# Group-norm averaging matmuls in two of their places, and the shared loop driver of the first layer's main phase

A Trainium2 kernel in raw Bass, reviewed for correctness before it was run.

## The reference

~~~python
import numpy as np
import jax
import jax.numpy as jnp
def _softmax(x, axis=-1):
    return jax.nn.softmax(x, axis=axis)
def _gelu(x):
    return jax.nn.gelu(x, approximate=True)
def _silu(x):
    return jax.nn.silu(x)
def _sigmoid(x):
    return jax.nn.sigmoid(x)
def _layernorm(x, axis=-1, eps=1e-5):
    m = jnp.mean(x, axis=axis, keepdims=True)
    v = jnp.var(x, axis=axis, keepdims=True)
    return (x - m) / jnp.sqrt(v + eps)
def _scatter_add(tgt, idx, src, axis=0):
    return tgt.at[idx].add(src)
def _segment_sum(src, seg, n):
    return jax.ops.segment_sum(src, seg, n)
kernel_name = 'mk_conv_preact_d2_conv_nchw64_c01b0d'
def setup_inputs(seed: int = 0):
    np.random.seed(seed)
    _w = jnp.asarray
    def _rec_inputs():
        import jax
        import jax.numpy as jnp
        _gk = jax.random.key(seed)
        x = -0.0003929 + 0.9999 * jax.random.normal(jax.random.fold_in(_gk, 1), (4, 64, 256, 256), jnp.float32)
        return x
    x = _rec_inputs()
    def _L0_conv_setup():
        import jax, jax.numpy as jnp
        import numpy as np
        PATCH = 8
        def _to_patches(t):
            b, c, H, W = t.shape
            t = t.reshape(b, c, H // PATCH, PATCH, W // PATCH, PATCH)
            return t.transpose(0, 1, 2, 4, 3, 5)
        def _from_patches(t):
            b, c, h, w, p1, p2 = t.shape
            return t.transpose(0, 1, 2, 4, 3, 5).reshape(b, c, h * p1, w * p2)
        key = jax.random.key(seed)
        ks = jax.random.split(key, 8)
        dim = 64
        hid = dim * 6
        x = jax.random.normal(ks[0], (4, dim, 256, 256), dtype=jnp.float32)
        w_hidden = jax.random.normal(ks[1], (hid, dim), dtype=jnp.float32) * 0.05
        b_hidden = jax.random.normal(ks[2], (hid,), dtype=jnp.float32) * 0.02
        w_dw = jax.random.normal(ks[3], (hid, 3, 3), dtype=jnp.float32) * 0.1
        b_dw = jax.random.normal(ks[4], (hid,), dtype=jnp.float32) * 0.02
        w_proj = jax.random.normal(ks[5], (dim, dim * 2), dtype=jnp.float32) * 0.05
        b_proj = jax.random.normal(ks[6], (dim,), dtype=jnp.float32) * 0.02
        ln_w = jnp.ones((dim * 2,), dtype=jnp.float32)
        ln_b = jnp.zeros((dim * 2,), dtype=jnp.float32)
        return {'x': x, 'w_hidden': w_hidden, 'b_hidden': b_hidden, 'w_dw': w_dw, 'b_dw': b_dw, 'w_proj': w_proj, 'b_proj': b_proj, 'ln_w': ln_w, 'ln_b': ln_b}
    _L0_conv_all = _L0_conv_setup()
    _L0_conv_in = {k: v for k, v in _L0_conv_all.items() if k in ('w_hidden', 'b_hidden', 'w_dw', 'b_dw', 'w_proj', 'b_proj', 'ln_w', 'ln_b', )}
    del _L0_conv_all
    def _L1_conv_setup():
        import jax, jax.numpy as jnp
        import numpy as np
        BN_EPS = 1e-05
        def _involution(x, w_reduce, b_reduce, bn_gamma, bn_beta, w_span, b_span):
            B, C, H, W = x.shape
            xp = jnp.pad(x, ((0, 0), (0, 0), (1, 1), (1, 1)))
            patches = jnp.stack([xp[:, :, i:i + H, j:j + W] for i in range(3) for j in range(3)], axis=2)
            r = jnp.einsum('oc,bchw->bohw', w_reduce, x) + b_reduce[None, :, None, None]
            mu = r.mean(axis=(0, 2, 3), keepdims=True)
            var = r.var(axis=(0, 2, 3), keepdims=True)
            rn = (r - mu) * jax.lax.rsqrt(var + BN_EPS)
            rn = jax.nn.relu(rn * bn_gamma[None, :, None, None] + bn_beta[None, :, None, None])
            kern = jnp.einsum('kc,bchw->bkhw', w_span, rn) + b_span[None, :, None, None]
            return jnp.einsum('bkhw,bckhw->bchw', kern, patches)
        key = jax.random.key(seed)
        ks = jax.random.split(key, 4)
        B, C, H, W = (8, 64, 128, 128)
        return {'x': jax.random.normal(ks[0], (B, C, H, W), jnp.float32), 'w_reduce': jax.random.normal(ks[1], (C, C), jnp.float32) * 0.05, 'b_reduce': jnp.zeros((C,), jnp.float32), 'bn_gamma': jnp.ones((C,), jnp.float32), 'bn_beta': jnp.zeros((C,), jnp.float32), 'w_span': jax.random.normal(ks[2], (9, C), jnp.float32) * 0.05, 'b_span': jnp.zeros((9,), jnp.float32), 'w_conv2': jax.random.normal(ks[3], (C, C, 3, 3), jnp.float32) * 0.02, 'b_conv2': jnp.zeros((C,), jnp.float32)}
    _L1_conv_all = _L1_conv_setup()
    _L1_conv_in = {k: v for k, v in _L1_conv_all.items() if k in ('w_reduce', 'b_reduce', 'bn_gamma', 'bn_beta', 'w_span', 'b_span', 'w_conv2', 'b_conv2', )}
    del _L1_conv_all
    return {
        "x": x,
        "L0_conv_w_hidden": _L0_conv_in["w_hidden"],
        "L0_conv_b_hidden": _L0_conv_in["b_hidden"],
        "L0_conv_w_dw": _L0_conv_in["w_dw"],
        "L0_conv_b_dw": _L0_conv_in["b_dw"],
        "L0_conv_w_proj": _L0_conv_in["w_proj"],
        "L0_conv_b_proj": _L0_conv_in["b_proj"],
        "L0_conv_ln_w": _L0_conv_in["ln_w"],
        "L0_conv_ln_b": _L0_conv_in["ln_b"],
        "L1_conv_w_reduce": _L1_conv_in["w_reduce"],
        "L1_conv_b_reduce": _L1_conv_in["b_reduce"],
        "L1_conv_bn_gamma": _L1_conv_in["bn_gamma"],
        "L1_conv_bn_beta": _L1_conv_in["bn_beta"],
        "L1_conv_w_span": _L1_conv_in["w_span"],
        "L1_conv_b_span": _L1_conv_in["b_span"],
        "L1_conv_w_conv2": _L1_conv_in["w_conv2"],
        "L1_conv_b_conv2": _L1_conv_in["b_conv2"],
    }
def reference(x, L0_conv_w_hidden, L0_conv_b_hidden, L0_conv_w_dw, L0_conv_b_dw, L0_conv_w_proj, L0_conv_b_proj, L0_conv_ln_w, L0_conv_ln_b, L1_conv_w_reduce, L1_conv_b_reduce, L1_conv_bn_gamma, L1_conv_bn_beta, L1_conv_w_span, L1_conv_b_span, L1_conv_w_conv2, L1_conv_b_conv2):
    import jax
    import jax.numpy as jnp
    def _L0_conv_ref(x, w_hidden, b_hidden, w_dw, b_dw, w_proj, b_proj, ln_w, ln_b):
        import jax, jax.numpy as jnp
        import numpy as np
        PATCH = 8
        def _to_patches(t):
            b, c, H, W = t.shape
            t = t.reshape(b, c, H // PATCH, PATCH, W // PATCH, PATCH)
            return t.transpose(0, 1, 2, 4, 3, 5)
        def _from_patches(t):
            b, c, h, w, p1, p2 = t.shape
            return t.transpose(0, 1, 2, 4, 3, 5).reshape(b, c, h * p1, w * p2)
        hidden = jnp.einsum('bchw,oc->bohw', x, w_hidden) + b_hidden[None, :, None, None]
        hid = hidden.shape[1]
        hidden = jax.lax.conv_general_dilated(hidden, w_dw[:, None, :, :], window_strides=(1, 1), padding='SAME', feature_group_count=hid, dimension_numbers=('NCHW', 'OIHW', 'NCHW')) + b_dw[None, :, None, None]
        q, k, v = jnp.split(hidden, 3, axis=1)
        q_fft = jnp.fft.rfft2(_to_patches(q))
        k_fft = jnp.fft.rfft2(_to_patches(k))
        out = jnp.fft.irfft2(q_fft * k_fft, s=(PATCH, PATCH))
        out = _from_patches(out).astype(x.dtype)
        mu = jnp.mean(out, axis=1, keepdims=True)
        var = jnp.var(out, axis=1, keepdims=True)
        out = (out - mu) / jnp.sqrt(var + 1e-05) * ln_w[None, :, None, None] + ln_b[None, :, None, None]
        output = v * out
        return jnp.einsum('bchw,oc->bohw', output, w_proj) + b_proj[None, :, None, None]
    def _L1_conv_ref(x, w_reduce, b_reduce, bn_gamma, bn_beta, w_span, b_span, w_conv2, b_conv2):
        import jax, jax.numpy as jnp
        import numpy as np
        BN_EPS = 1e-05
        def _involution(x, w_reduce, b_reduce, bn_gamma, bn_beta, w_span, b_span):
            B, C, H, W = x.shape
            xp = jnp.pad(x, ((0, 0), (0, 0), (1, 1), (1, 1)))
            patches = jnp.stack([xp[:, :, i:i + H, j:j + W] for i in range(3) for j in range(3)], axis=2)
            r = jnp.einsum('oc,bchw->bohw', w_reduce, x) + b_reduce[None, :, None, None]
            mu = r.mean(axis=(0, 2, 3), keepdims=True)
            var = r.var(axis=(0, 2, 3), keepdims=True)
            rn = (r - mu) * jax.lax.rsqrt(var + BN_EPS)
            rn = jax.nn.relu(rn * bn_gamma[None, :, None, None] + bn_beta[None, :, None, None])
            kern = jnp.einsum('kc,bchw->bkhw', w_span, rn) + b_span[None, :, None, None]
            return jnp.einsum('bkhw,bckhw->bchw', kern, patches)
        z = jax.nn.softplus(_involution(x, w_reduce, b_reduce, bn_gamma, bn_beta, w_span, b_span))
        y = jax.lax.conv_general_dilated(z, w_conv2, window_strides=(1, 1), padding=((1, 1), (1, 1)))
        y = y + b_conv2[None, :, None, None]
        return jax.nn.softplus(y)
    def _gn(v, G=32, eps=1e-5):
        B_, C_, H_, W_ = v.shape
        g = v.reshape(B_, G, C_ // G, H_, W_)
        m = jnp.mean(g, axis=(2, 3, 4), keepdims=True)
        s = jnp.var(g, axis=(2, 3, 4), keepdims=True)
        return ((g - m) / jnp.sqrt(s + eps)).reshape(v.shape)
    def _ln_c(v, eps=1e-6):
        m = jnp.mean(v, axis=1, keepdims=True)
        s = jnp.var(v, axis=1, keepdims=True)
        return (v - m) / jnp.sqrt(s + eps)
    def _ln_t(v, eps=1e-5):
        m = jnp.mean(v, axis=-1, keepdims=True)
        s = jnp.var(v, axis=-1, keepdims=True)
        return (v - m) / jnp.sqrt(s + eps)
    def _to_tokens(v):
        B_, C_, H_, W_ = v.shape
        return v.reshape(B_, C_, H_ * W_).transpose(0, 2, 1)
    def _from_tokens(t, like):
        B_, C_, H_, W_ = like.shape
        return t.transpose(0, 2, 1).reshape(B_, C_, H_, W_)
    x = x + _L0_conv_ref(_gn(x), L0_conv_w_hidden, L0_conv_b_hidden, L0_conv_w_dw, L0_conv_b_dw, L0_conv_w_proj, L0_conv_b_proj, L0_conv_ln_w, L0_conv_ln_b)
    x = x + _L1_conv_ref(_gn(x), L1_conv_w_reduce, L1_conv_b_reduce, L1_conv_bn_gamma, L1_conv_bn_beta, L1_conv_w_span, L1_conv_b_span, L1_conv_w_conv2, L1_conv_b_conv2)
    return x
_drawn_inputs = setup_inputs
def setup_inputs(seed=0):
    import zlib
    import numpy as np
    out = dict(_drawn_inputs(seed))
    spreads = {'L0_conv_ln_w': (1.0, 0.6),
     'L0_conv_ln_b': (0.0, 0.8),
     'L1_conv_b_reduce': (0.0, 0.8),
     'L1_conv_bn_gamma': (1.0, 0.6),
     'L1_conv_bn_beta': (0.0, 0.8),
     'L1_conv_b_span': (0.0, 0.479),
     'L1_conv_b_conv2': (0.0, 0.1)}
    factors = {'L0_conv_b_hidden': 8.0, 'L0_conv_b_proj': 3.08}
    for name, (base, spread) in spreads.items():
        noise = np.random.default_rng([zlib.crc32(name.encode()), seed]).standard_normal(out[name].shape)
        drawn = base * np.exp(spread * noise) if base else spread * noise
        out[name] = jnp.asarray(drawn.astype(out[name].dtype))
    for name, factor in factors.items():
        out[name] = (out[name] * factor).astype(out[name].dtype)
    return out
~~~

## The kernel before

This version passed the check below.

Parts that the change does not touch are left out, as marked.

~~~python
from contextlib import ExitStack
import numpy as np
import concourse.bass as bass
from concourse import mybir
ALU = mybir.AluOpType
ACT = mybir.ActivationFunctionType
AX_X = mybir.AxisListType.X
F32 = mybir.dt.float32
F16 = mybir.dt.float16
BF16 = mybir.dt.bfloat16
EXP_AND_LN = 6
RMAX = bass.bass_isa.ReduceOp.max
P = 128
C = 64
W = 256
WP = W + 2
PATCH = 8
R = 8
KQ = 4 * C
KV = KQ + P
XTRA = 9
GN_EPS = 1e-5
LN_EPS = 1e-5
BN_EPS = 1e-5
WSCALE = 256.0
GCOL = 64
ORDER = [0, 2, 1, 3]
TAPS = [(dr, dc) for dr in (-1, 0, 1) for dc in (-1, 0, 1)]
def strips_of_layer1(strips):
    return (strips + 1 + 3) // 4 * 4
def build_program(nc, A, NI, S):
    NS = NI * S
    ROWS = NS * R
    NG = NS * 4
    NB = NS // 2
    N1 = strips_of_layer1(NS)
    Y1R = R * (N1 + 2) + 10
    y1 = nc.dram_tensor("y1_scratch", (C, Y1R, W), F32, kind="Internal").ap()
    v_rows = nc.dram_tensor("v_rows_scratch", (11, P), F32, kind="Internal").ap()
    k_stack = nc.dram_tensor("k_stack_scratch", (2, 4, 32, 3, 256), BF16, kind="Internal").ap()
    y1_by_parity = y1.rearrange("c (r two) w -> c two r w", two=2)
    out_by_parity = A["out"].rearrange("c (r two) w -> c two r w", two=2)
    with ExitStack() as ctx:
        def sb(name, shape, dt=F32):
            return ctx.enter_context(nc.sbuf_tensor(name, shape, dt))
        def sem(name):
            return ctx.enter_context(nc.semaphore(name))
        bank_pair = [ctx.enter_context(nc.psum_tensor(f"banks{i}", [P, 2, 512], F32)) for i in range(4)]
# ... lines 49 to 75 left out
        tab0 = sb("tab0", [P, NS + 2, 6])
        x_stats = sb("x_stats", [P, NB, 24])
        with ExitStack() as ph:
            def tsb(name, shape, dt=F32):
                return ph.enter_context(nc.sbuf_tensor(name, shape, dt))
# ... lines 81 to 99 left out
            loaded = ph.enter_context(nc.semaphore("weights_loaded"))
            step = ph.enter_context(nc.semaphore("weight_step"))
            maxed = ph.enter_context(nc.semaphore("weight_max"))
            zeroed = ph.enter_context(nc.semaphore("zeros_made"))
            stored = ph.enter_context(nc.semaphore("zeros_stored"))
            turned = ph.enter_context(nc.semaphore("v_rows_turned"))
            v_loaded = ph.enter_context(nc.semaphore("v_rows_loaded"))
            transforms_loaded = ph.enter_context(nc.semaphore("transforms_loaded"))
            v_cleared = ph.enter_context(nc.semaphore("v_rows_cleared"))
            blk = ph.enter_context(nc.Block())
            loads = [(wh[:, 0:KQ], "wh"), (w_dw[:, :, 0:KQ], "w_dw"), (bh[:, 0:KQ], "b_hidden_rows"),
                     (bdw[:, 0:KQ], "w_dw_rows"), (bd[:, 0:KQ], "b_dw_rows"),
                     (b_sel[:], "b_sel"), (ln_wb[:], "ln_wb"), (proj_w[:], "w_projT"),
                     (wh[0:C, KQ:KV], "v_hiddenT"), (wh[C:P, KQ:KV], "v_hiddenT"),
                     (mean_w[:], "mean_w"), (b_proj[:], "b_proj"), (y_shift[:], "conv_b"), (tab0[:], "tab0"), (pair_avg[:], "pair_avg"),
                     (tap_w[:], "v_vecs")]
            @blk.sync
            def _(sp):
                with nc.allow_non_contiguous_dma(reason="eleven short rows, once"):
                    sp.dma_start(v_rows.rearrange("k p -> p k"), A["v_vecs"]).then_inc(turned, 16)
                for dst, name in loads:
                    sp.dma_start(dst, A[name]).then_inc(loaded, 16)
                with nc.allow_non_contiguous_dma(reason="short rows of the transforms, once"):
                    for part in range(2):
                        for half in range(2):
# ... lines 125 to 167 left out
            def _(v):
# ... lines 169 to 239 left out
                then(v.tensor_copy(w_lo_one[C:P, 1, :], btap[C:P]))
        def group_norm_params(blk_sems, v, layer, mv, tmp, i0, i1, averages):
            step, asked, answered, count = blk_sems
            images = slice(i0, i1)
            def then(ins):
                count[0] += 1
# ... lines 246 to 251 left out
            v.tensor_copy(tmp[:, 2, :], mean).then_inc(asked, 1)
            v.wait_ge(answered, 1)
            then(v.tensor_copy(tmp[:, 0:2, :], averages[:, 0:2 * (i1 - i0)].rearrange("p (a i) -> p a i", a=2)))
            then(v.tensor_tensor(tmp[:, 2, :], tmp[:, 0, :], tmp[:, 0, :], ALU.mult))
            then(v.tensor_tensor(tmp[:, 2, :], tmp[:, 1, :], tmp[:, 2, :], ALU.subtract))
            v.tensor_scalar(tmp[:, 2, :], tmp[:, 2, :], 0.0, GN_EPS, ALU.max, ALU.add).then_inc(asked, 1)
            v.wait_ge(answered, 2)
            then(v.reciprocal(gn_scale[:, layer, images], tmp[:, 2, :]))
            then(v.scalar_tensor_tensor(gn_bias[:, layer, images], tmp[:, 0, :], -1.0, gn_scale[:, layer, images],
                                        ALU.mult, ALU.mult))
            return then
        def group_norm_root(act, asked, answered, tmp):
            act.wait_ge(asked, 2)
            act.activation(tmp[:, 2, :], tmp[:, 2, :], ACT.Sqrt).then_inc(answered, 1)
        IT = NB // NI
        LEAD = 2 if NI > 1 else 0
        with ExitStack() as ph:
            CH = 2 * R
            NC = (IT + LEAD) // 2
            NST = CH * W // 512
            xc = ph.enter_context(nc.sbuf_tensor("xc", [P, 2, CH * W], F32))
            mv = ph.enter_context(nc.sbuf_tensor("mv", [P, 1, 2], F32))
            tmp = ph.enter_context(nc.sbuf_tensor("tmp", [P, 3, 1], F32))
            loaded = [ph.enter_context(nc.semaphore(f"chunk_loaded{i}")) for i in range(2)]
            used = ph.enter_context(nc.semaphore("chunk_used"))
            step = ph.enter_context(nc.semaphore("gn0_step"))
            asked = ph.enter_context(nc.semaphore("gn0_asked"))
            answered = ph.enter_context(nc.semaphore("gn0_answered"))
            blk = ph.enter_context(nc.Block())
            @blk.sync
            def _(sp):
                for i in range(NC):
                    if i >= 2:
                        sp.wait_ge(used, i - 1)
                    for h in range(2):
                        row = 1 + 2 * CH * i + CH * h
                        sp.dma_start(xc[C * h:C * h + C, i % 2, :].rearrange("p (r w) -> p r w", w=W),
                                     A["x"][:, row:row + CH, :]).then_inc(loaded[i % 2], 16)
            @blk.vector
            def _(v):
                for i in range(NC):
                    v.wait_ge(loaded[i % 2], 32 * (i // 2 + 1))
                    for n in range(NST):
                        last = v.bn_stats(x_stats[:, 2 * i + n // 4, 6 * (n % 4):6 * (n % 4) + 6],
                                          xc[:, i % 2, 512 * n:512 * n + 512])
                    last.then_inc(used, 1)
                v.wait_ge(used, NC)
                v.bn_aggr(mv[:, 0, :], x_stats[:, 0:IT, :].rearrange("p a k -> p (a k)")).then_inc(step, 1)
                v.wait_ge(step, 1)
                then = group_norm_params((step, asked, answered, [1]), v, 0, mv, tmp, 0, 1, bank[0])
                for col, src in ((0, gn_scale), (1, gn_bias)):
                    then(v.tensor_copy(tab0[:, 0:S, col:col + 1], src[:, 0:1, 0:1].to_broadcast([P, S, 1])))
            @blk.scalar
            def _(act):
                group_norm_root(act, asked, answered, tmp)
            @blk.tensor
            def _(pe):
                pe.wait_ge(asked, 1)
                pe.matmul(bank[0][:, 0:2], pair_avg[:], tmp[:, 0:2, :].rearrange("p a i -> p (a i)"),
                          start=True, stop=True).then_inc(answered, 1)
        y_stats = sb("y_stats", [P, NS * 2, 6])
        with ExitStack() as ph:
            def tsb(name, shape, dt=F32):
                return ph.enter_context(nc.sbuf_tensor(name, shape, dt))
            def tsem(name):
                return ph.enter_context(nc.semaphore(name))
            SL = R + 3
            SLP = R + 4
            xr = [tsb(f"xr{b}", [P, SL, W]) for b in range(2)]
            x_res = [tsb(f"x_res{b}", [P, R, 2 * GCOL]) for b in range(2)]
            xn = tsb("xn", [P, W, SLP])
            hi_all = tsb("hi_all", [P, WP, SLP], F16)
            hl_all = tsb("hl_all", [P, WP, SLP], F16)
            hi_lo = [[tsb(f"hi_lo{b}_{d}", [P, WP, R], F16) for d in range(3)] for b in range(2)]
            hi_pair = [tsb(f"hi_pair{b}", [P, WP, R], F16) for b in range(2)]
            hi_ind = [tsb(f"hi_ind{b}", [P, WP, R], F16) for b in range(2)]
            hi_side = [tsb(f"hi_side{b}", [P, WP, R], F16) for b in range(2)]
            par = [tsb(f"par{b}", [P, 6]) for b in range(2)]
            ind = tsb("ind", [P, W, R], F16)
            qk = tsb("qk", [P, 4, KQ])
            q_re = tsb("q_re", [P, 512])
            q_im = tsb("q_im", [P, 512])
            k_swap = tsb("k_swap", [P, 512])
            u = tsb("u", [P, 512])
            u_im = tsb("u_im", [P, 512])
            u_mean = tsb("u_mean", [P, 4])
            v_s = [tsb(f"v_s{i}", [P, 512]) for i in range(4)]
            w_v = [tsb(f"w_v{i}", [P, 512]) for i in range(4)]
            sq = [tsb(f"sq{i}", [P, 512]) for i in range(2)]
            rs = tsb("rs", [P, 512])
            t_n = tsb("t_n", [P, 512])
            eps = tsb("eps", [P, 1])
            xs = tsb("xs", [P, R * W])
            mv = tsb("mv0", [P, 1, 2])
            tmp = tsb("tmp0", [P, 3, 1])
            g_root = tsb("root0", [P, 4])
# ... lines 348 to 366 left out
            k_freq = tsem("k_freq")
            k_swapped = tsem("k_swapped")
            q_copied = tsem("q_copied")
            q_im_ready = tsem("q_im_ready")
            k_read = tsem("k_read")
            u_made = tsem("u_made")
            u_step = tsem("u_step")
            u_summed = tsem("u_summed")
            means_ready = tsem("means_ready")
            u_ready = tsem("u_ready")
            inv_done = tsem("inv_done")
            sq_ready = tsem("sq_ready")
            w_ready = tsem("w_ready")
            var_done = tsem("var_done")
            log_ready = tsem("log0_ready")
            rs_ready = tsem("rs_ready")
            fin_done = tsem("fin_done")
            fin_read = tsem("fin_read")
            fin_step = tsem("fin_step")
            pair_ready = tsem("pair_ready")
            y_stored = [tsem(f"y_stored{b}") for b in range(2)]
            xs_loaded = tsem("xs_loaded")
            xs_read = tsem("xs_read")
            gn_step = tsem("gn0_next_step")
            gn_asked = tsem("gn0_next_asked")
            gn_answered = tsem("gn0_next_answered")
            blk = ph.enter_context(nc.Block())
            b_qk, b_f, b_v, b_y, b_o, b_var = (bank[0], bank[1]), (bank[2], bank[3]), bank[4], bank[5], bank[6], bank[7]
            freq = bank_pair[1][:].rearrange("p a (t c) -> p (a t) c", c=KQ)
            b_q, b_k = freq[:, :, 0:P], freq[:, :, P:KQ]
            by_block = lambda t: t.rearrange("p (g c) -> p g c", c=P)
            hidden_v = bank_pair[2][:].rearrange("p a n -> p (a n)")[:, 182:842].rearrange("p (c r) -> p c r", r=R + 2)
            by_column = lambda t: t.rearrange("p (c r) -> p c r", r=R)
            def run(eng, body, tail=None):
                body(0, True, NI > 1, None, False)
                start = 1
                for n in range(1, NI):
                    with eng.Fori(start, n * IT - 2) as i:
                        body(i, False, True, None, False)
                    with eng.Fori(n * IT - 2, n * IT - 1) as i:
                        body(i, False, n < NI - 1, n, False)
                    start = n * IT - 1
                with eng.Fori(start, NB - 1) as i:
                    body(i, False, False, None, False)
                with eng.Fori(NB - 1, NB) as i:
                    body(i, False, False, None, True)
                if tail:
                    tail()
            @blk.sync
            def _(sp):
                def load(row, b):
                    sp.dma_start(xr[b][0:C, 1:SL, :], A["x"][:, bass.ds(row, R + 2), :]).then_inc(x_loaded[b], 16)
                    sp.dma_start(xr[b][C:P, 0:SL - 1, :], A["x"][:, bass.ds(row, R + 2), :]).then_inc(x_loaded[b], 16)
                def load_res(row, b):
                    for h in range(2):
                        sp.dma_start(x_res[b][C * h:C * h + C],
                                     A["x"][:, bass.ds(row, R), 2 * GCOL * h:2 * GCOL * h + 2 * GCOL]).then_inc(res_loaded[b], 16)
                def store(row, b):
                    for h in range(2):
                        sp.dma_start(y1[:, bass.ds(row, R), 2 * GCOL * h:2 * GCOL * h + 2 * GCOL],
                                     ys[b][C * h:C * h + C]).then_inc(y_stored[b], 16)
                def load_stats(row):
                    for h in range(2):
                        sp.dma_start(xs[C * h:C * h + C].rearrange("p (r w) -> p r w", w=W),
                                     A["x"][:, bass.ds(row + R * h, R), :]).then_inc(xs_loaded, 16)
                def body(i, first, stats, image, last):
                    if stats:
                        row = (i + (IT + LEAD)) * (2 * R) + 1
                        if first:
                            load_stats(row)
                        else:
                            row, read = sp.snap(row), sp.snap(i + 0)
                            sp.wait_ge(xs_read, read)
                            load_stats(row)
                    for b in range(2):
                        if not (last and b == 1):
                            of, halves_before = i * 2 * R + (b + 2) * R, i * 4 + 2 * b + 2
                            if not first:
                                of, halves_before = sp.snap(of), sp.snap(halves_before)
                            sp.wait_ge(xn_made, halves_before)
# ... lines 447 to 456 left out
                for b in range(2):
                    load(R * b, b)
                    load_res(R * b + 1, b)
                run(sp, body)
                sp.wait_ge(pair_ready, 2 * NS)
                store(NS * R, 1)
# ... lines 463 to 467 left out
            def _(pool):
# ... lines 469 to 488 left out
                def less_mean(i, k):
                    pool.wait_ge(means_ready, i * 8 + k)
                    u4 = u[:].rearrange("p (t c) -> p t c", t=4)
                    nc.gpsimd.tensor_tensor(u4, u4, u_mean[:].unsqueeze(2).to_broadcast([P, 4, P]), ALU.subtract)\
                        .then_inc(u_ready, 1)
                def body(i, first, stats, image, last):
                    for k in range(8):
                        if k % 4 == 2:
# ... lines 497 to 504 left out
                def tail():
                    imaginary(NB, 0, True)
                    less_mean(NB, 0)
                pool.wait_ge(xn_masked, 1)
                for half in range(2):
                    low_parts(0, half)
                run(pool, body, tail)
            @blk.tensor
            def _(pe):
# ... lines 514 to 527 left out
                def conv_v(b, cg, before_last):
                    n = 0
                    def one(src, dc, w):
                        nonlocal n
                        px = src[:, GCOL * cg + dc + 1:GCOL * cg + dc + 1 + GCOL, :].rearrange("p c r -> p (c r)")
                        r = pe.matmul(b_v[:], w, px, start=n == 0, stop=n == 13)
                        n += 1
                        return r
# ... lines 536 to 542 left out
                def hidden(b, cg):
                    for h in range(2):
                        cols = slice(GCOL * cg + 33 * h, GCOL * cg + 33 * h + 33)
                        out = hidden_v[:, 33 * h:33 * h + 33]
                        pe.matmul(out[:, :, 0:R], hid_hi[:], hi_lo[b][0][:, cols, :], start=True, stop=False)
                        pe.matmul(out[:, :, R:R + 2], hid_hi[:], hi_lo[b][2][:, cols, R - 2:R], start=False, stop=False)
                        pe.matmul(out[:, :, 2:R + 2], hid_lo[:], hi_ind[b][:, cols, :], start=False, stop=False)
                        pe.matmul(out[:, :, 0:2], hid_lo_top[:], hi_pair[b][:, cols, 0:2], start=False, stop=False)
                        last = pe.matmul(out[:, :, 0:2], hid_bias_top[:], hi_ind[b][:, cols, 0:2], start=False, stop=True)
                    last.then_inc(v_hidden, 1)
                def project(i, k):
                    pe.wait_ge(log_ready, i * 4 + (k - 2) // 2)
                    pe.wait_ge(w_ready, i * 8 + (k - 2))
                    if not (k and isinstance(i, int) and i == NB):
                        pe.wait_ge(v_tapped, i * 32 + 8 * (k // 2))
                    for h in range(2):
                        pe.matmul(b_var[C * h:C * h + C, :], proj_shift[:], v_s[(k + h) % 4][:], start=True, stop=True)
                    for h in range(2):
                        last = pe.matmul(b_y[C * h:C * h + C, :], proj_scale[:], w_v[(k + h) % 4][:], start=True, stop=True)
                    last.then_inc(fin_done, 1)
                def inverse(i, k, any_before):
                    pe.wait_ge(u_ready, i * 8 + k)
                    if any_before:
                        pe.wait_ge(w_ready, i * 8 + (k - 1))
                    by_patch = b_o[:].rearrange("c (half t p x) -> c p t half x", half=2, t=2, p=2)
                    for p in range(2):
                        for t in range(2):
                            block = slice(P * (2 * p + t), P * (2 * p + t) + P)
                            last = pe.matmul(by_patch[:, p, t], u[:, block], idft[:], start=True, stop=True)
                    last.then_inc(inv_done, 1)
                def forward():
                    for part in range(2):
                        for half in range(2):
                            for p in range(2):
                                px, fr = slice(C * p, C * p + C), slice(C * part + 32 * half, C * part + 32 * half + 32)
                                last = pe.matmul(b_f[p][fr, :], dft[px, part, :], qk[px, 2 * half:2 * half + 2, :],
                                                 start=True, stop=True)
                    last.then_inc(k_freq, 1)
                def transform_ready(i, k, any_before):
                    pe.wait_ge(qk_copied, i * 16 + (2 * k + 2))
                    if any_before:
                        pe.wait_ge(k_read, i * 8 + k)
                        pe.wait_ge(q_copied, i * 8 + k)
                def variance(i, k, any_before):
                    pe.wait_ge(sq_ready, i * 8 + (k - 1))
                    if any_before:
                        pe.wait_ge(fin_read, i * 4 + (k - 3) // 2)
                    for h in range(2):
                        last = pe.matmul(b_var[C * h:C * h + C, :], mean_w[:, 0:C], sq[(k + h + 1) % 2][:], start=True, stop=True)
                    last.then_inc(var_done, 1)
                def averages(image):
                    pe.wait_ge(gn_asked, 2 * image - 1)
                    for q in range(4):
                        for a in range(2):
                            made = pe.matmul(b_v[32 * q:32 * q + 32, a:a + 1], pair_avg[:, 32 * q:32 * q + 32], tmp[:, a, :],
                                             start=True, stop=True)
                    made.then_inc(gn_answered, 1)
                    pe.wait_ge(gn_asked, 2 * image)
                def body(i, first, stats, image, last):
                    for k in range(8):
                        b = k // 4
                        cg = ORDER[k % 4]
                        if k % 4 == 0:
                            pe.wait_ge(stacks_ready, i * 2 + (b + 1))
                            pe.wait_ge(hi_made, i * 2 + (b + 1))
                        for t in range(4):
                            if t % 2 == 0 and not (first and k == 0):
                                pe.wait_ge(qk_copied, i * 16 + (2 * k - 1 + t // 2))
                            made = conv(b, b_qk[t // 2][:, KQ * (t % 2):KQ * (t % 2) + KQ], 4 * cg + t)
                            if t % 2:
                                made.then_inc(qk_conv, 1)
                            if t == 0 and k % 2 == 0 and not (first and k == 0):
                                transform_ready(i, k - 1, True)
                                forward()
                            if t == 0 and not (first and k < 2):
                                inverse(i, k - 1, not (first and k == 2))
                            if t == 1 and k % 2:
                                pe.wait_ge(v_copied, i * 4 + (k + 1) // 2)
                                if not (first and k < 5):
                                    pe.wait_ge(fin_read, i * 4 + (k - 3) // 2)
                                hidden(b, cg)
                            if t == 2 and k % 2 == 0 and not (first and k < 4):
                                project(i, k)
                            if t == 3 and k % 2 and not (first and k < 3):
                                variance(i, k, not (first and k < 5))
                        if k % 2 == 0:
                            if not (first and k == 0):
                                pe.wait_ge(v_tapped, i * 32 + 8 * (k // 2))
                            if image is not None and k == 4:
                                averages(image)
                            conv_v(b, cg, lambda: transform_ready(i, k, not (first and k == 0))).then_inc(v_conv, 1)
                            forward()
                def tail():
                    transform_ready(NB, -1, True)
                    forward()
                    inverse(NB, -1, True)
                    project(NB, 0)
                    inverse(NB, 0, True)
                    variance(NB, 1, True)
                    project(NB, 2)
                run(pe, body, tail)
            @blk.scalar
            def _(act):
# ... lines 646 to 664 left out
                def v_copy(i, k, ring_used):
                    act.wait_ge(v_conv, i * 4 + (k // 2 + 1))
                    if ring_used:
                        act.wait_ge(fin_done, i * 4 + (k - 4) // 2 + 1)
                    act.activation(v_s[k % 4][:], b_v[:], ACT.Copy, scale=inv_wscale[:, 0:1]).then_inc(v_copied, 1)
                def middle_tap(i, k, ring_used):
                    act.wait_ge(v_hidden, i * 4 + (k + 1) // 2)
# ... lines 672 to 695 left out
                def next_root(image):
# ... lines 697 to 699 left out
                    act.activation(g_root[:, 1:2], g_root[:, 0:1], ACT.Exp, scale=-0.5).then_inc(gn_answered, 1)
                def body(i, first, stats, image, last):
                    for k in range(8):
                        if image is not None and k == 6:
# ... lines 704 to 722 left out
                def tail():
                    freq_copy(NB, 0, True)
                    square(NB, 0, True)
                    square(NB, 1, True)
                    root(NB, 1)
                act.add_instruction(mybir.InstLoadActFuncSet(name=nc.get_next_instruction_name(),
                                                             act_func_set_id=EXP_AND_LN, engine=mybir.EngineType.Activation, ins=[], outs=[]))
# ... lines 730 to 733 left out
                normed(1, 1, 0)
                run(act, body, tail)
            @blk.vector
            def _(v):
# ... lines 738 to 777 left out
                def times_v(i, k, ring_used):
                    v.wait_ge(sq_ready, i * 8 + (k - 1))
                    if k % 2:
                        v.wait_ge(v_tapped, i * 32 + 8 * ((k - 1) // 2))
                    else:
                        v.wait_ge(v_copied, i * 4 + k // 2)
                    if ring_used:
                        v.wait_ge(fin_done, i * 4 + (k - 6) // 2 + 1)
                    v.tensor_tensor(w_v[(k - 2) % 4][:], b_o[:], v_s[(k - 2) % 4][:], ALU.mult).then_inc(w_ready, 1)
                def taps(i, k, n0, n1):
                    v_out = by_column(v_s[k % 4][:])
                    for n in range(n0, n1):
                        t = n if n < 4 else n + 1
                        dr, dc = TAPS[t]
                        if n == 0:
                            v.wait_ge(v_begun, i * 4 + (k + 1) // 2)
                        else:
                            v.wait_ge(v_tapped, i * 32 + (8 * ((k - 1) // 2) + n))
                        v.scalar_tensor_tensor(v_out, hidden_v[:, 1 + dc:GCOL + 1 + dc, 1 + dr:R + 1 + dr], tap_w[:, t:t + 1],
# ... lines 797 to 822 left out
                def x_chunk(i):
                    v.wait_ge(xs_loaded, i * 32 + 32)
                    for n in range(4):
                        last = v.bn_stats(x_stats[:, bass.ds(i + (IT + LEAD), 1), 6 * n:6 * n + 6].rearrange("p a k -> p (a k)"),
                                          xs[:, 512 * n:512 * n + 512])
                    last.then_inc(xs_read, 1)
# ... lines 829 to 832 left out
                def next_means(image):
                    mean, var = mv[:, :, 0], mv[:, :, 1]
                    v.wait_ge(xs_read, (image + 1) * IT - (IT + LEAD))
                    then(v.bn_aggr(mv[:, 0, :], x_stats[:, image * IT:image * IT + IT, :].rearrange("p a k -> p (a k)")))
                    then(v.tensor_tensor(tmp[:, 0, :], mean, mean, ALU.mult))
                    then(v.tensor_tensor(tmp[:, 1, :], tmp[:, 0, :], var, ALU.add))
                    v.tensor_copy(tmp[:, 0, :], mean).then_inc(gn_asked, 1)
                def next_variance(image):
                    v.wait_ge(gn_answered, 3 * image - 2)
                    v.tensor_copy(tmp[:, 0:2, :], b_v[:, 0:2].rearrange("p (a i) -> p a i", i=1)).then_inc(gn_step, 1)
                    gn_steps[0] += 1
                    v.wait_ge(gn_step, gn_steps[0])
# ... lines 845 to 847 left out
                def next_params(image):
# ... lines 849 to 855 left out
                    for col, src in ((0, gn_scale), (1, gn_bias)):
                        then(v.tensor_copy(tab0[:, S * image:S * image + S, col:col + 1],
                                           src[:, 0:1, image:image + 1].to_broadcast([P, S, 1])))
                def body(i, first, stats, image, last):
                    for k in range(8):
                        if image is not None and k == 2:
# ... lines 862 to 908 left out
        with ExitStack() as ph:
            def tsb(name, shape, dt=F32):
                return ph.enter_context(nc.sbuf_tensor(name, shape, dt))
            def tsem(name):
                return ph.enter_context(nc.semaphore(name))
# ... lines 914 to 932 left out
            NQ = NS // 4
# ... lines 934 to 952 left out
            def _(act):
                group_norm_root(act, asked, answered, tmp)
                act.wait_ge(asked, 4)
                act.activation(acc[:, 7:8], acc[:, 7:8], ACT.Sqrt).then_inc(answered, 1)
            @blk.tensor
            def _(pe):
                pe.wait_ge(asked, 1)
                pe.matmul(bank[0][:, 0:2 * NI], pair_avg[:], tmp[:, 0:2, :].rearrange("p a i -> p (a i)"),
                          start=True, stop=True).then_inc(answered, 1)
                pe.wait_ge(scaled, 1)
                pe.matmul(bank[1][:, 0:NI], wr[:], gn_bias[:, 1, :], start=True, stop=True).then_inc(answered, 1)
                def products(img, j, b, first):
                    i = img * (NQ // NI) + j
# ... lines 966 to 982 left out
                pe.wait_ge(asked, 3)
                pe.matmul(bank[1][:, 0:2], half_avg[:], acc[:, 0:2], start=True, stop=True).then_inc(answered, 1)
            @blk.vector
            def _(v):
                PERI = 2 * NS // NI
# ... lines 988 to 1001 left out
                with v.Fori(0, NQ) as i:
                    for b in range(4):
                        for h in range(2):
                            v.wait_ge(r_made, i * 8 + (2 * b + h + 1))
                            v.bn_stats(rst[:, bass.ds(i * 4 + b, 1), 6 * h:6 * h + 6].rearrange("p a k -> p (a k)"),
                                       bank[2 + 2 * (b % 2) + h][:]).then_inc(r_read, 1)
                v.wait_ge(r_read, 2 * NS)
                for i in range(NI):
                    last = v.bn_aggr(rmv[:, i, :], rst[:, S * i:S * i + S, :].rearrange("p a k -> p (a k)"))
                then(last)
                v.wait_ge(answered, 3)
                then(v.tensor_copy(const[:], bank[1][:, 0:NI]))
                then(v.tensor_tensor(rmv[:, :, 0], rmv[:, :, 0], const[:], ALU.add))
# ... lines 1015 to 1018 left out
                v.tensor_copy(acc[:, 2:4], acc[:, 0:2]).then_inc(asked, 1)
                v.wait_ge(answered, 4)
                then(v.tensor_scalar(acc[:, 4:6], bank[1][:, 0:2], 1.0 / NI, None, ALU.mult))
                then(v.tensor_tensor(acc[:, 6:7], acc[:, 4:5], acc[:, 4:5], ALU.mult))
                then(v.tensor_tensor(acc[:, 7:8], acc[:, 5:6], acc[:, 6:7], ALU.subtract))
                v.tensor_scalar(acc[:, 7:8], acc[:, 7:8], 0.0, BN_EPS, ALU.max, ALU.add).then_inc(asked, 1)
                v.wait_ge(answered, 5)
                then(v.reciprocal(acc[:, 7:8], acc[:, 7:8]))
                then(v.tensor_tensor(bn_alpha[:], acc[:, 7:8], vecs[:, 1:2], ALU.mult))
# ... lines 1028 to 1039 left out
        with ExitStack() as ph:
            def tsb(name, shape, dt=F32):
                return ph.enter_context(nc.sbuf_tensor(name, shape, dt))
            def tsem(name):
                return ph.enter_context(nc.semaphore(name))
# ... lines 1045 to 1108 left out
            NB1 = N1 // 4
            def run1(eng, body):
                body(0, True)
                if NB1 > 1:
# ... lines 1113 to 1115 left out
            def _(sp):
# ... lines 1117 to 1122 left out
                def store(r, b):
                    for h in range(2):
                        sp.dma_start(out_by_parity[:, h, bass.ds(r, 4), :], by_row(res[b][C * h:C * h + C]))\
                            .then_inc(out_stored[b], 16)
                def stack_parts(made, b):
                    sp.wait_ge(third_made, made)
                    sp.dma_start(k_stack[b % 2].rearrange("q j p f -> (q j) p f"), k_parts[:]).then_inc(parts_stored, 16)
                def stack_back(h, b):
                    for p in range(3):
                        sp.dma_start(by_half(kern_parts[b][C * h + 18 * p:C * h + 18 * p + 18]),
                                     k_stack[b % 2, 2 * h:2 * h + 2, 0:18, p, :].rearrange("w j f -> j w f")).then_inc(parts_stacked[b % 2], 16)
                def body(i, first):
                    for k in range(4):
                        to, of, of_a, of_a1 = (i * 16 + n for n in (4 * (k - 3), 4 * (k + 2), 4 * (k + 2), 4 * (k + 2) + 1))
# ... lines 1137 to 1158 left out
                for dst, name in ((conv_w[:], "conv_w"), (conv_b[:], "conv_b"), (span_w[:], "span_w")):
                    sp.dma_start(dst, A[name][:, 0:32] if name == "span_w" else A[name]).then_inc(w_loaded, 16)
                for q in range(4):
                    sp.dma_start(span_b[32 * q:32 * q + 18], A["span_b"][0:18]).then_inc(w_loaded, 16)
# ... lines 1163 to 1179 left out
            def _(pool):
# ... lines 1181 to 1185 left out
                last.then_inc(zeroed, 1)
                def body(i, first):
                    for k in range(4):
                        if not (first and k < 3):
# ... lines 1190 to 1204 left out
            def _(pe):
# ... lines 1206 to 1217 left out
                def conv(b, h, products):
# ... lines 1219 to 1222 left out
                    if n == 5:
                        last.then_inc(conv_done[h], 1)
                def body(i, first):
                    for k in range(4):
                        b = k % 2
# ... lines 1228 to 1281 left out
            def _(act):
# ... lines 1283 to 1344 left out
                def conv_log(v, b):
                    act.wait_ge(exp2_step, v * 3 + 3)
                    act.activation(ab2[b][:], ab2[b][:], ACT.Ln, bias=1.0).then_inc(log2_ready, 1)
                def body(i, first):
                    for k in range(4):
                        any_1, any_2 = not (first and k < 1), not (first and k < 2)
# ... lines 1351 to 1393 left out
            def _(v):
# ... lines 1395 to 1414 left out
                def residual(i, k, age, h):
# ... lines 1416 to 1425 left out
                    v.scalar_tensor_tensor(res[b][:, part], b_c[h][:], neg_b[:, 0:1], flat(xb[rb])[:, part],
                                           ALU.max, ALU.add).then_inc(resid_added[h], 1)
                def body(i, first):
                    for k in range(4):
                        b = k % 2
# ... lines 1431 to 1529 left out
def kernel(**inputs):
# ... lines 1531 to 1534 left out
    NI, _, H, _ = x.shape
    S = H // R
# ... lines 1537 to 1583 left out
    for name, a in arrays.items():
        feeds[f"in_{name}_dram"] = a
        A[name] = nc.dram_tensor(f"in_{name}_dram", a.shape, mybir.dt.from_np(a.dtype), kind="ExternalInput").ap()
    A["out"] = nc.dram_tensor("out_0_dram", (C, R * N1, W), F32, kind="ExternalOutput").ap()
# ... lines 1588 to 1592 left out
~~~

## The change

The first image's group-norm average is now made as eight matmuls, one per 32-partition column strip and statistic, while the averages made inside the main loop become two full-width matmuls. The loop driver `run`, shared by all engines, now peels the first trip of each steady stretch into its own single-trip loop. It also folds the stretch after the last image into the same `for n` loop. The work done on each block, and its order, are meant to stay as they were.

~~~diff
--- before.py
+++ after.py
@@ -306,10 +306,13 @@
                 group_norm_root(act, asked, answered, tmp)
             @blk.tensor
             def _(pe):
                 pe.wait_ge(asked, 1)
-                pe.matmul(bank[0][:, 0:2], pair_avg[:], tmp[:, 0:2, :].rearrange("p a i -> p (a i)"),
-                          start=True, stop=True).then_inc(answered, 1)
+                for q in range(4):
+                    for a in range(2):
+                        made = pe.matmul(bank[0][32 * q:32 * q + 32, a:a + 1], pair_avg[:, 32 * q:32 * q + 32], tmp[:, a, :],
+                                         start=True, stop=True)
+                made.then_inc(answered, 1)
         y_stats = sb("y_stats", [P, NS * 2, 6])
         with ExitStack() as ph:
             def tsb(name, shape, dt=F32):
                 return ph.enter_context(nc.sbuf_tensor(name, shape, dt))
@@ -399,16 +402,18 @@
             by_column = lambda t: t.rearrange("p (c r) -> p c r", r=R)
             def run(eng, body, tail=None):
                 body(0, True, NI > 1, None, False)
                 start = 1
-                for n in range(1, NI):
-                    with eng.Fori(start, n * IT - 2) as i:
-                        body(i, False, True, None, False)
-                    with eng.Fori(n * IT - 2, n * IT - 1) as i:
-                        body(i, False, n < NI - 1, n, False)
+                for n in range(1, NI + 1):
+                    end = n * IT - 2 if n < NI else NB - 1
+                    for i0, i1 in ((start, start + 1), (start + 1, end)):
+                        if i0 < i1:
+                            with eng.Fori(i0, i1) as i:
+                                body(i, False, n < NI, None, False)
+                    if n < NI:
+                        with eng.Fori(end, end + 1) as i:
+                            body(i, False, n < NI - 1, n, False)
                     start = n * IT - 1
-                with eng.Fori(start, NB - 1) as i:
-                    body(i, False, False, None, False)
                 with eng.Fori(NB - 1, NB) as i:
                     body(i, False, False, None, True)
                 if tail:
                     tail()
@@ -591,12 +596,10 @@
                         last = pe.matmul(b_var[C * h:C * h + C, :], mean_w[:, 0:C], sq[(k + h + 1) % 2][:], start=True, stop=True)
                     last.then_inc(var_done, 1)
                 def averages(image):
                     pe.wait_ge(gn_asked, 2 * image - 1)
-                    for q in range(4):
-                        for a in range(2):
-                            made = pe.matmul(b_v[32 * q:32 * q + 32, a:a + 1], pair_avg[:, 32 * q:32 * q + 32], tmp[:, a, :],
-                                             start=True, stop=True)
+                    for a in range(2):
+                        made = pe.matmul(b_v[:, a:a + 1], pair_avg[:], tmp[:, a, :], start=True, stop=True)
                     made.then_inc(gn_answered, 1)
                     pe.wait_ge(gn_asked, 2 * image)
                 def body(i, first, stats, image, last):
                     for k in range(8):
~~~

## The check

The check is the build for the chip, then a run in the instruction-level simulator with its race detector on. The run must end, and the outputs must be finite and agree with the reference within bounds. The ways it can end:

A. it passes
B. a data race: two accesses to the same memory (SBUF, PSUM or DRAM) that nothing orders, a PSUM bank conflict among them
C. a semaphore race: a wait that different increments can meet, or an increment or clear that is not ordered with a wait and can change what the wait sees
D. deadlock or hang: instructions wait on each other for ever, whether the build finds the cycle, the simulator stops, or the run times out
E. NaN or inf turns up in an output or on the way
F. wrong values: finite, but they differ from the reference by more than the check allows
G. a read of memory that was never written or still holds another tile's data, or an access out of bounds
H. the build refuses the kernel: no space, an operand or instruction that the hardware rules do not allow, or a check of the builder such as low-precision accumulation
I. the chip stops the program with an error

## The review, before the run

**Trip coverage of `run`.** This place deserves the least trust, because five engines share it and most semaphore counts are functions of `i`.
- The shapes give S = 256/8 = 32, NI = 4, NS = 128, NB = 64, IT = 16.
- Before, after block 0: 1–13 with stats, 14 image 1, 15–29, 30 image 2, 31–45, 46 image 3 with stats off, 47–62 without stats, 63 last.
- After:
  - n=1: (1,2), (2,14), (14,15)
  - n=2: (15,16), (16,30), (30,31)
  - n=3: (31,32), (32,46), (46,47)
  - n=4: end = NB-1 = 63, so (47,48), (48,63)
  - then (63,64)
- Every block from 1 to 63 runs once, in order.

**Flags.** Plain trips pass `n < NI`, which is True for n = 1..3 and False for n = 4, as before. Image trips still pass `n < NI - 1` and `n`. The last statistics load is at i = 45, which is chunk 45 + 18 = 63, within NB. An empty stretch (`end == start`) would wrongly run a trip, but every stretch here has at least 13 trips. The `if i0 < i1` guard covers the second piece.

**Semaphores across the peeled trips.** Waits such as `pe.wait_ge(v_tapped, i * 32 + 8 * (k // 2))` depend on `i` and on flags, not on which Python loop traced the body. All engines call the same `run`, so the dynamic stream of increments is unchanged. The trace-time counter that is visible, `gn_steps[0]`, advances in the image-only helpers, and those are still traced three times. A trace-time counter in a plain body would already have failed in the multi-trip loops.

**Registers and code size.** There are now 11 counted loops per engine instead of 7. Single-trip `Fori` was already used for image and last blocks. The sync engine's `sp.snap(...)` is called in more traced bodies. If snapped registers outlived their loop, the build could run out. The code shown does not settle this, and it is the main remaining doubt.

**First-image average, `bank[0][32 * q:32 * q + 32, a:a + 1]`.**
- Four strips and two columns write all 128 × 2 values that `averages[:, 0:2 * (i1 - i0)]` reads, so nothing unwritten is read.
- `tmp` is [P, 3, 1], so `tmp[:, a, :]` is a legal one-column moving operand. `pair_avg[:, 32q:32q+32]` gives the right output rows.
- The second `start=True` in a quadrant clears written-bits over the bank. The Trainium skill's PSUM page says that clears bits and not data, and no later matmul accumulates there. The first column survives.
- `answered` still rises by one, on the last matmul. The TensorE page says matmuls complete in program order, so that one increment covers all eight. The old in-loop `averages` had this exact form and passed.
- The operands are ready behind `pe.wait_ge(asked, 1)`, as before.

**In-loop average, `b_v[:, a:a + 1]` with `pair_avg[:]`.**
- Stationary 128 × 128, moving 128 × 1, output 128 × 1 in one bank: legal, and the same sums.
- `gn_answered` still gets one increment from `made`, so `v.wait_ge(gn_answered, 3 * image - 2)` is unchanged.
- Bank 4 is quiet. At k = 4 the tensor engine has waited for `v_tapped` at i*32 + 16, so the taps of the previous group have finished reading `hidden_v`. The `v_copied` wait at k = 3 precedes `hidden`.
- Columns 0–1 lie outside `hidden_v`, which starts at column 182.
- `conv_v` overwrites the bank only after `pe.wait_ge(gn_asked, 2 * image)`. The vector engine reads `b_v[:, 0:2]` before its second `gn_asked` increment of that image, as before.
- Both forms clear the bits of the same four quadrants, and the following `conv_v` opens with `start=n == 0`.

**Numerics.** Each output is the same dot product over 128 partitions, so results should not move.

Chances: A 93%, B 1%, C 1%, D 1%, E 0.5%, F 1%, G 0.5%, H 1.5%, I 0.5%.
Forecast: A

## The result

The version passed the check.

## An earlier try

An earlier version of this change failed with a data race:

~~~text
PsumBankConflict: PSUM bank conflict (core 0): PE WRITE(banks2) and the earlier PE WRITE(banks2) both use PSUM bank 4, partitions 0-31, and nothing orders them: the earlier instruction is PE instruction #9676 and engine PE is only synchronized with PE instructions through #9603. PSUM collision: two Tensor Engine matmuls from different row tiles (stationary operands at SBUF partitions 0 and 64, tiling mode 64x32) write the same PSUM bank quadrant (partitions 0-31 and 0-31) without ordering. The PE array runs different row tiles of one tiling mode concurrently; on trn2 this is NRT error 1004 (PSUM_COLLISION) at 4 or more fp32 columns per matmul and silently wrong sums at 1-2 columns. Order the two with a semaphore wait, or put them on different banks. (neuron-cc's scheduler fences such pairs, in a pass concourse does not run; Tile serializes the accesses to each PSUM bank.)
Prior Instruction I-4845 :  PE Matmult wait:S[gn0_next_asked]>=1 out=[dt.float32@banks2_set:[[1024, 32], [1, 1]]] in=[dt.float32@tmp0_set:[[3, 64], [1, 1]], dt.float32@pair_avg_set:[[128, 64], [1, 32]]] start_tensor_calc=True stop_tensor_calc=False tile_size=(64, 32) tile_position=(0, 0) 
[cut]
~~~

From that version to this one:

~~~diff
--- before.py
+++ after.py
@@ -301,20 +301,23 @@
                 then = group_norm_params((step, asked, answered, [1]), v, 0, mv, tmp, 0, 1, bank[0])
                 for col, src in ((0, gn_scale), (1, gn_bias)):
                     then(v.tensor_copy(tab0[:, 0:S, col:col + 1], src[:, 0:1, 0:1].to_broadcast([P, S, 1])))
             @blk.scalar
             def _(act):
                 group_norm_root(act, asked, answered, tmp)
             @blk.tensor
             def _(pe):
                 pe.wait_ge(asked, 1)
-                pe.matmul(bank[0][:, 0:2], pair_avg[:], tmp[:, 0:2, :].rearrange("p a i -> p (a i)"),
-                          start=True, stop=True).then_inc(answered, 1)
+                for q in range(4):
+                    for a in range(2):
+                        made = pe.matmul(bank[0][32 * q:32 * q + 32, a:a + 1], pair_avg[:, 32 * q:32 * q + 32], tmp[:, a, :],
+                                         start=True, stop=True)
+                made.then_inc(answered, 1)
         y_stats = sb("y_stats", [P, NS * 2, 6])
         with ExitStack() as ph:
             def tsb(name, shape, dt=F32):
                 return ph.enter_context(nc.sbuf_tensor(name, shape, dt))
             def tsem(name):
                 return ph.enter_context(nc.semaphore(name))
             SL = R + 3
             SLP = R + 4
             xr = [tsb(f"xr{b}", [P, SL, W]) for b in range(2)]
@@ -394,30 +397,28 @@
             b_qk, b_f, b_v, b_y, b_o, b_var = (bank[0], bank[1]), (bank[2], bank[3]), bank[4], bank[5], bank[6], bank[7]
             freq = bank_pair[1][:].rearrange("p a (t c) -> p (a t) c", c=KQ)
             b_q, b_k = freq[:, :, 0:P], freq[:, :, P:KQ]
             by_block = lambda t: t.rearrange("p (g c) -> p g c", c=P)
             hidden_v = bank_pair[2][:].rearrange("p a n -> p (a n)")[:, 182:842].rearrange("p (c r) -> p c r", r=R + 2)
             by_column = lambda t: t.rearrange("p (c r) -> p c r", r=R)
             def run(eng, body, tail=None):
                 body(0, True, NI > 1, None, False)
                 start = 1
-                if IT > 4:
-                    with eng.Fori(1, 2) as i:
-                        body(i, False, NI > 1, None, False)
-                    start = 2
-                for n in range(1, NI):
-                    with eng.Fori(start, n * IT - 2) as i:
-                        body(i, False, True, None, False)
-                    with eng.Fori(n * IT - 2, n * IT - 1) as i:
-                        body(i, False, n < NI - 1, n, False)
+                for n in range(1, NI + 1):
+                    end = n * IT - 2 if n < NI else NB - 1
+                    for i0, i1 in ((start, start + 1), (start + 1, end)):
+                        if i0 < i1:
+                            with eng.Fori(i0, i1) as i:
+                                body(i, False, n < NI, None, False)
+                    if n < NI:
+                        with eng.Fori(end, end + 1) as i:
+                            body(i, False, n < NI - 1, n, False)
                     start = n * IT - 1
-                with eng.Fori(start, NB - 1) as i:
-                    body(i, False, False, None, False)
                 with eng.Fori(NB - 1, NB) as i:
                     body(i, False, False, None, True)
                 if tail:
                     tail()
             @blk.sync
             def _(sp):
                 def load(row, b):
                     sp.dma_start(xr[b][0:C, 1:SL, :], A["x"][:, bass.ds(row, R + 2), :]).then_inc(x_loaded[b], 16)
                     sp.dma_start(xr[b][C:P, 0:SL - 1, :], A["x"][:, bass.ds(row, R + 2), :]).then_inc(x_loaded[b], 16)
@@ -590,24 +591,20 @@
                 def variance(i, k, any_before):
                     pe.wait_ge(sq_ready, i * 8 + (k - 1))
                     if any_before:
                         pe.wait_ge(fin_read, i * 4 + (k - 3) // 2)
                     for h in range(2):
                         last = pe.matmul(b_var[C * h:C * h + C, :], mean_w[:, 0:C], sq[(k + h + 1) % 2][:], start=True, stop=True)
                     last.then_inc(var_done, 1)
                 def averages(image):
                     pe.wait_ge(gn_asked, 2 * image - 1)
-                    for q in range(4):
-                        for a in range(2):
-                            for h in range(2):
-                                rows = slice(C * h, C * h + C)
-                                made = pe.matmul(b_v[32 * q:32 * q + 32, a:a + 1], pair_avg[rows, 32 * q:32 * q + 32],
-                                                 tmp[rows, a, :], start=h == 0, stop=h == 1)
+                    for a in range(2):
+                        made = pe.matmul(b_v[:, a:a + 1], pair_avg[:], tmp[:, a, :], start=True, stop=True)
                     made.then_inc(gn_answered, 1)
                     pe.wait_ge(gn_asked, 2 * image)
                 def body(i, first, stats, image, last):
                     for k in range(8):
                         b = k // 4
                         cg = ORDER[k % 4]
                         if k % 4 == 0:
                             pe.wait_ge(stacks_ready, i * 2 + (b + 1))
                             pe.wait_ge(hi_made, i * 2 + (b + 1))
~~~

## Which parts matter

Each of these was run through the same check:

- the change without its part at lines 310 to 311 (from `pe.matmul(bank[0][:, 0:2], pair_avg[:], tmp[:, 0:2, :].rearrange("p a `) of the kernel before: passed the check
- the change without its part at lines 403 to 410 (from `for n in range(1, NI):`) of the kernel before: passed the check
- the change without its part at lines 595 to 598 (from `for q in range(4):`) of the kernel before: passed the check

## Why

**The averaging matmuls, and what the earlier try shows.** The failed try split the contraction in `averages` into halves: `pair_avg[rows, 32 * q:32 * q + 32]` with `rows = slice(C * h, C * h + C)`. Both halves wrote the same 32 partitions of bank 4. The race report names stationary operands at SBUF partitions 0 and 64, tiling mode 64x32, with nothing ordering them. The printed prior instruction waits on `gn0_next_asked` at 1, which is `2 * image - 1` for image 1. Program order on the PE and the pair `start=h == 0, stop=h == 1` did not count as ordering.

In both changed places the passing version contracts over all 128 partitions.
- `pe.matmul(b_v[:, a:a + 1], pair_avg[:], tmp[:, a, :], start=True, stop=True)` has a single row tile, and so does each of the eight strip matmuls in `bank[0]`.
- The strips differ only in output columns of the array, so they land in different quadrants. The Trainium skill's PSUM page says different column tiles may write one bank at the same time, in disjoint partitions, while different row tiles may not.
- Within a quadrant, the `a = 0` and `a = 1` matmuls share one tile position. The kernel before used the same eight-strip form in its in-loop `averages` and passed.

**Written-bits.** Every averaging matmul has `start=True`, so the second clears the bank's bits in its quadrants. It leaves the first column's data, and nothing accumulates there. `conv_v` then opens with `start=n == 0`.

**Bank 4 in the main loop.** At `k == 4` the PE has passed `pe.wait_ge(v_tapped, i * 32 + 8 * (k // 2))`, which is `i * 32 + 16`. By then the taps of the hidden tile made at `k = 3` are done. The bank is held until `pe.wait_ge(gn_asked, 2 * image)`. The reader is `v.tensor_copy(tmp[:, 0:2, :], b_v[:, 0:2]...)`. The line that raises `gn_asked` afterwards is left out, but the change does not touch it.

**Increments.** Both forms raise their semaphore once, on the last matmul. One increment per matmul would give two per image in the main loop, and `v.wait_ge(gn_answered, 3 * image - 2)` could pass too early (not run).

**The loop driver.** With IT = 16, NI = 4 and NB = 64, the trips are 1, 2–13, 14; 15, 16–29, 30; 31, 32–45, 46; 47, 48–62; 63. Each block runs once, in the old order, with the old flags. A wrong flag would show in the last stretch: with statistics still on at i = 47, the column `i + (IT + LEAD)` would be 65, while `x_stats` has 64 (not run). The new driver does depend on size. If `start == end`, the piece `(start, start + 1)` runs a block that the image loop then runs again. That cannot occur at IT = 16.

**Runs with a part left out.** Each of the three parts can be put back to its old form and the check still passes. So none of them is needed to make the others correct. The full pass also shows that the 12 counted loops that `run` now makes on each engine, against 8 before, build.

**Not settled.** The runs do not show what the change gains, since the check measures no time. Sizes with a short stretch were not run.

## On a chip

The simulator's race detector models the row-tile collision, as its message shows, and the code now issues no such pair in the averaging matmuls. The Trainium skill's PSUM page supports column strips sharing a bank in different quadrants, but no run on a chip is shown. Nothing shown says whether the peeled loops or the wider matmuls change the run time there.

## The review in hindsight

The forecast was right. Two steps decided it: listing the trips from 1 to 63 with their flags, and the line "The old in-loop `averages` had this exact form and passed." The warning that an empty stretch "would wrongly run a trip" was also correct and was rightly closed by the real sizes.

One count is wrong, without effect on the forecast: `run` makes 12 counted loops per engine where it made 8, and the review's 11 and 7 leave out the last one, `eng.Fori(NB - 1, NB)`.

There is also a gap. The review was right to use program order ("matmuls complete in program order") to let one increment cover all eight matmuls, and right about the written-bits. But for the eight strips it did not ask which tiles of the PE array they occupy. The earlier try shows that two PE writes into one bank quadrant can count as unordered. The missing check is short: every `pair_avg` operand here spans all 128 partitions, so there is only one row tile.

The register doubt, named as the main one remaining, was closed by the build.

## What to carry to other kernels

When a matmul is split or rejoined, note the starting partition of each stationary operand and the bank quadrant of each output. Two row tiles of one tiling mode must not write one bank quadrant without a wait or an explicit drain between them, even on the same engine and inside one accumulation group. Splitting the output columns over quadrants, with every stationary operand spanning all 128 partitions, drew no such report here. When a shared loop driver is rewritten, list every trip with its flags at the real sizes, and look for a stretch that can become empty.
